# A change to a kernel

A Trainium2 kernel in Tile. Each change is traced through the code before it is run; then its result is given, and at the end why.

## The reference

~~~python
import numpy as np
import jax
import jax.numpy as jnp
def _softmax(x, axis=-1):
    return jax.nn.softmax(x, axis=axis)
def _gelu(x):
    return jax.nn.gelu(x, approximate=True)
def _silu(x):
    return jax.nn.silu(x)
def _sigmoid(x):
    return jax.nn.sigmoid(x)
def _layernorm(x, axis=-1, eps=1e-05):
    m = jnp.mean(x, axis=axis, keepdims=True)
    v = jnp.var(x, axis=axis, keepdims=True)
    return (x - m) / jnp.sqrt(v + eps)
def _scatter_add(tgt, idx, src, axis=0):
    return tgt.at[idx].add(src)
def _segment_sum(src, seg, n):
    return jax.ops.segment_sum(src, seg, n)
kernel_name = 'mk_xattn_ffn_d1_seqx_r2_cab811'
def setup_inputs(seed: int=0):
    np.random.seed(seed)
    _w = jnp.asarray
    def _rec_inputs():
        import jax
        import jax.numpy as jnp
        _rk = jax.random.key(seed)
        x = -0.0002928 + 1 * jax.random.normal(jax.random.fold_in(_rk, 1), (8, 100, 512), jnp.float32)
        _lenS = 100 - jax.random.randint(jax.random.fold_in(_rk, 7), (8,), 0, max(1, 100 // 4) + 1, jnp.int32)
        _lenS2 = 722 - jax.random.randint(jax.random.fold_in(_rk, 8), (8,), 0, max(1, 722 // 4) + 1, jnp.int32)
        _ctx_1024P = jax.random.normal(jax.random.fold_in(_rk, 11), (8, 16, 512), jnp.float32)
        _ctx_1024c = jax.random.dirichlet(jax.random.fold_in(_rk, 511), 0.3 * jnp.ones((16,), jnp.float32), (8, 722))
        _ctx_1024t = jnp.einsum('bsk,bkd->bsd', _ctx_1024c, _ctx_1024P)
        _ctx_1024t = _ctx_1024t * jax.lax.rsqrt(jnp.mean(jnp.square(_ctx_1024t)) + 1e-12) * 0.953939
        ctx_1024 = -1.39393e-06 + 0.999914 * (_ctx_1024t + 0.3 * jax.random.normal(jax.random.fold_in(_rk, 611), (8, 722, 512), jnp.float32))
        return (x, ctx_1024)
    x, ctx_1024 = _rec_inputs()
    def _L0_xattn_setup():
        import jax, jax.numpy as jnp
        import numpy as np
        D_MODEL = 512
        N_HEADS = 16
        HEAD_DIM = D_MODEL // N_HEADS
        def sparsemax(x):
            x = x - jnp.max(x, axis=-1, keepdims=True)
            zs = -jnp.sort(-x, axis=-1)
            L = x.shape[-1]
            rho = jnp.arange(1, L + 1, dtype=x.dtype)
            cssv = jnp.cumsum(zs, axis=-1) - 1.0
            support = zs > cssv / rho
            k = jnp.maximum(jnp.sum(support, axis=-1, keepdims=True), 1)
            tau = jnp.take_along_axis(cssv, k - 1, axis=-1) / k.astype(x.dtype)
            return jnp.clip(x - tau, 0.0)
        def _split_heads(x):
            B, L, _ = x.shape
            return x.reshape(B, L, N_HEADS, HEAD_DIM).transpose(0, 2, 1, 3)
        key = jax.random.key(seed)
        ks = jax.random.split(key, 11)
        B, L = (2, 1024)
        s = 0.02
        inp = {'q': jax.random.normal(ks[0], (B, L, D_MODEL), jnp.float32), 'k': jax.random.normal(ks[1], (B, L, D_MODEL), jnp.float32), 'v': jax.random.normal(ks[2], (B, L, D_MODEL), jnp.float32), 'Wq': jax.random.normal(ks[3], (D_MODEL, D_MODEL), jnp.float32) * s, 'bq': jnp.zeros((D_MODEL,), jnp.float32), 'Wk': jax.random.normal(ks[4], (D_MODEL, D_MODEL), jnp.float32) * s, 'bk': jnp.zeros((D_MODEL,), jnp.float32), 'Wv': jax.random.normal(ks[5], (D_MODEL, D_MODEL), jnp.float32) * s, 'bv': jnp.zeros((D_MODEL,), jnp.float32), 'Wo': jax.random.normal(ks[6], (D_MODEL, D_MODEL), jnp.float32) * s, 'bo': jnp.zeros((D_MODEL,), jnp.float32)}
        return inp
    _L0_xattn_all = _L0_xattn_setup()
    _L0_xattn_in = {k: v for k, v in _L0_xattn_all.items() if k in ('Wq', 'bq', 'Wk', 'bk', 'Wv', 'bv', 'Wo', 'bo')}
    del _L0_xattn_all
    def _L0_ffn_setup():
        import jax, jax.numpy as jnp
        import numpy as np
        INPUT_SIZE = 512
        OUTPUT_SIZE = 512
        key = jax.random.key(seed)
        kx, kt, kp, ktn, kpn = jax.random.split(key, 5)
        x = jax.random.normal(kx, (8, 1024, INPUT_SIZE), dtype=jnp.float32)
        theta = jax.random.normal(kt, (INPUT_SIZE, OUTPUT_SIZE), dtype=jnp.float32) * 0.02
        phi = jax.random.normal(kp, (INPUT_SIZE, OUTPUT_SIZE), dtype=jnp.float32) * 0.02
        theta_noise = jax.random.normal(ktn, (INPUT_SIZE, OUTPUT_SIZE), dtype=jnp.float32) * 0.01
        phi_noise = jax.random.normal(kpn, (INPUT_SIZE, OUTPUT_SIZE), dtype=jnp.float32) * 0.01
        return {'x': x, 'theta': theta, 'phi': phi, 'theta_noise': theta_noise, 'phi_noise': phi_noise}
    _L0_ffn_all = _L0_ffn_setup()
    _L0_ffn_in = {k: v for k, v in _L0_ffn_all.items() if k in ('theta', 'phi', 'theta_noise', 'phi_noise')}
    del _L0_ffn_all
    return {'x': x, 'ctx_1024': ctx_1024, 'L0_xattn_Wq': _L0_xattn_in['Wq'], 'L0_xattn_bq': _L0_xattn_in['bq'], 'L0_xattn_Wk': _L0_xattn_in['Wk'], 'L0_xattn_bk': _L0_xattn_in['bk'], 'L0_xattn_Wv': _L0_xattn_in['Wv'], 'L0_xattn_bv': _L0_xattn_in['bv'], 'L0_xattn_Wo': _L0_xattn_in['Wo'], 'L0_xattn_bo': _L0_xattn_in['bo'], 'L0_ffn_theta': _L0_ffn_in['theta'], 'L0_ffn_phi': _L0_ffn_in['phi'], 'L0_ffn_theta_noise': _L0_ffn_in['theta_noise'], 'L0_ffn_phi_noise': _L0_ffn_in['phi_noise']}
def reference(x, ctx_1024, L0_xattn_Wq, L0_xattn_bq, L0_xattn_Wk, L0_xattn_bk, L0_xattn_Wv, L0_xattn_bv, L0_xattn_Wo, L0_xattn_bo, L0_ffn_theta, L0_ffn_phi, L0_ffn_theta_noise, L0_ffn_phi_noise):
    import jax
    import jax.numpy as jnp
    def _L0_xattn_ref(q, k, v, Wq, bq, Wk, bk, Wv, bv, Wo, bo):
        import jax, jax.numpy as jnp
        import numpy as np
        D_MODEL = 512
        N_HEADS = 16
        HEAD_DIM = D_MODEL // N_HEADS
        def sparsemax(x):
            x = x - jnp.max(x, axis=-1, keepdims=True)
            zs = -jnp.sort(-x, axis=-1)
            L = x.shape[-1]
            rho = jnp.arange(1, L + 1, dtype=x.dtype)
            cssv = jnp.cumsum(zs, axis=-1) - 1.0
            support = zs > cssv / rho
            k = jnp.maximum(jnp.sum(support, axis=-1, keepdims=True), 1)
            tau = jnp.take_along_axis(cssv, k - 1, axis=-1) / k.astype(x.dtype)
            return jnp.clip(x - tau, 0.0)
        def _split_heads(x):
            B, L, _ = x.shape
            return x.reshape(B, L, N_HEADS, HEAD_DIM).transpose(0, 2, 1, 3)
        qh = _split_heads(q @ Wq + bq)
        kh = _split_heads(k @ Wk + bk)
        vh = _split_heads(v @ Wv + bv)
        scale = HEAD_DIM ** (-0.5)
        scores = jnp.einsum('bhqd,bhkd->bhqk', qh, kh) * scale
        attn = sparsemax(scores)
        out = jnp.einsum('bhqk,bhkd->bhqd', attn, vh)
        B, L = (q.shape[0], q.shape[1])
        out = out.transpose(0, 2, 1, 3).reshape(B, L, D_MODEL)
        return out @ Wo + bo
    def _L0_ffn_ref(x, theta, phi, theta_noise, phi_noise):
        import jax, jax.numpy as jnp
        import numpy as np
        INPUT_SIZE = 512
        OUTPUT_SIZE = 512
        real = jnp.einsum('bti,io->bto', x, jnp.cos(theta + theta_noise))
        imag = jnp.einsum('bti,io->bto', x, jnp.sin(phi + phi_noise))
        return jnp.sqrt(real * real + imag * imag)
    x = x + _L0_xattn_ref(_layernorm(x, axis=-1), ctx_1024, ctx_1024, L0_xattn_Wq, L0_xattn_bq, L0_xattn_Wk, L0_xattn_bk, L0_xattn_Wv, L0_xattn_bv, L0_xattn_Wo, L0_xattn_bo)
    x = x + _L0_ffn_ref(_layernorm(x, axis=-1), L0_ffn_theta, L0_ffn_phi, L0_ffn_theta_noise, L0_ffn_phi_noise)
    return x
~~~

## The kernel

This version passes the check below.

~~~python
import math
from contextlib import ExitStack
import concourse.bass as bass
import concourse.tile as tile
from concourse import mybir
from concourse.bass import ds
from concourse.masks import make_identity
from concourse._compat import with_exitstack
FP = mybir.dt.float32
I32 = mybir.dt.int32
AF = mybir.ActivationFunctionType
ALU = mybir.AluOpType
AX = mybir.AxisListType
PSUM = bass.MemoryType.PSUM
B, Q, S, DM = 8, 100, 722, 512
H, HD = 16, 32
P = 128
NG = DM // P
HG = P // HD
NR = HG * Q
NFULL = NR // P
LEFT = NR - NFULL * P
NT = NG * NFULL + 1
SH = S // 2
CK = 121
NC = 6
SP = CK * NC
GT = NFULL * 2 + 1
SCALE = HD ** -0.5
EPS = 1e-5
N_NEWTON = 5
N_NEWTON_ALL = 20
RESIDUAL = 4e-6
TWO_PI = 2.0 * math.pi
INV_2PI = 1.0 / TWO_PI
C1 = 6.28125
C2 = 1.93500518798828125e-3
C3 = TWO_PI - C1 - C2
MAGIC = 1.5 * 2.0 ** 23
@with_exitstack
def xattn_ffn(
    ctx: ExitStack,
    tc: tile.TileContext,
    x: bass.AP,
    ctxT: bass.AP,
    wq: bass.AP,
    bq: bass.AP,
    wk: bass.AP,
    bk: bass.AP,
    wv: bass.AP,
    bv: bass.AP,
    wo: bass.AP,
    bo: bass.AP,
    theta: bass.AP,
    phi: bass.AP,
    theta_noise: bass.AP,
    phi_noise: bass.AP,
    out: bass.AP,
):
    nc = tc.nc
    const = ctx.enter_context(tc.tile_pool(name="const", bufs=1))
    big = ctx.enter_context(tc.tile_pool(name="big", bufs=1))
    vpool = ctx.enter_context(tc.tile_pool(name="vpool", bufs=2))
    rows = ctx.enter_context(tc.tile_pool(name="rows", bufs=1))
    work = ctx.enter_context(tc.tile_pool(name="work", bufs=2))
    small = ctx.enter_context(tc.tile_pool(name="small", bufs=4))
    ps_sc = ctx.enter_context(tc.tile_pool(name="ps_sc", bufs=2, space=PSUM))
    ps_tr = ctx.enter_context(tc.tile_pool(name="ps_tr", bufs=1, space=PSUM))
    ps_m = ctx.enter_context(tc.tile_pool(name="ps_m", bufs=2, space=PSUM))
    ident = const.tile([P, P], FP, name="ident")
    make_identity(nc, ident)
    eps_t = const.tile([P, 1], FP, name="eps_t")
    nc.vector.memset(eps_t, EPS)
    half_pi = const.tile([P, 1], FP, name="half_pi")
    nc.vector.memset(half_pi, math.pi / 2)
    zero_b = const.tile([P, 1], FP, name="zero_b")
    nc.vector.memset(zero_b, 0.0)
    seg = const.tile([P, GT, 8], FP, name="seg")
    nc.vector.memset(seg, 1.0)
    nc.vector.memset(seg[:, :, 0:1], 0.0)
    inv_j = const.tile([P, GT, 8], FP, name="inv_j")
    for j in range(8):
        nc.vector.memset(inv_j[:, :, j : j + 1], 1.0 / (j + 1))
    resid = const.tile([P, B, NT], FP, name="resid")
    def load_w(w, name):
        t = const.tile([P, NG, DM], FP, name=name)
        nc.sync.dma_start(t, w.rearrange("(c p) f -> p c f", p=P))
        return t
    def load_bias_T(b, name):
        t = const.tile([P, NG], FP, name=name)
        nc.sync.dma_start(t, b)
        return t
    def load_bias_row(b, name):
        t = const.tile([P, DM], FP, name=name)
        nc.sync.dma_start(t, b.partition_broadcast(P))
        return t
    x_tiles = {}
    def load_x(b):
        x_t = rows.tile([Q, DM], FP, name="x_t", bufs=3)
        nc.sync.dma_start(x_t, x[ds(b, 1)].rearrange("o q d -> q (o d)"))
        return x_t
    def load_ctx(b):
        c_t = big.tile([P, NG, S], FP, name="c_t")
        nc.sync.dma_start(c_t, ctxT[ds(b, 1)].rearrange("o (c p) s -> p (o c) s", p=P))
        return c_t
    x_first = load_x(0)
    wq_sb = load_w(wq, "wq_sb")
    bq_sb = load_bias_T(bq, "bq_sb")
    c_first = load_ctx(0)
    wk_sb = load_w(wk, "wk_sb")
    bk_sb = load_bias_T(bk, "bk_sb")
    wv_sb = load_w(wv, "wv_sb")
    bv_sb = load_bias_row(bv, "bv_sb")
    bo_sb = load_bias_row(bo, "bo_sb")
    cos_sb = load_w(theta, "cos_sb")
    sin_sb = load_w(phi, "sin_sb")
    wo_sb = load_w(wo, "wo_sb")
    qb = const.tile([P, NG, NR + HD - LEFT], FP, name="qb")
    nc.gpsimd.memset(qb, 0.0)
    sbuf3 = [const.tile([P, GT, SP], FP, name=f"scores{i}") for i in range(3)]
    for t in sbuf3:
        nc.gpsimd.memset(t[:, :, S:], 0.0)
    def phases(w_sb, noise, quarter, bias_t, lo, hi):
        nv = noise.rearrange("(c p) f -> p c f", p=P)
        for c in range(NG):
            a = w_sb[:, c, :]
            n_t = work.tile([P, DM], FP, name="n_t")
            nc.sync.dma_start(n_t, nv[:, c, :])
            nc.gpsimd.tensor_tensor(a, a, n_t, ALU.add)
            nc.gpsimd.tensor_scalar(n_t, a, INV_2PI, quarter, ALU.mult, ALU.add)
            nc.gpsimd.tensor_scalar(n_t, n_t, MAGIC, 1.0, ALU.add, ALU.mult)
            nc.gpsimd.tensor_scalar(n_t, n_t, -MAGIC, -1.0, ALU.add, ALU.mult)
            for part in (C1, C2, C3):
                m_t = work.tile([P, DM], FP, name="m_t", bufs=1)
                nc.gpsimd.tensor_scalar(m_t, n_t, part, 1.0, ALU.mult, ALU.mult)
                nc.gpsimd.tensor_tensor(a, a, m_t, ALU.add)
            nc.gpsimd.tensor_scalar(a, a, hi, lo, ALU.min, ALU.max)
        for c in range(NG):
            nc.scalar.activation(w_sb[:, c, :], w_sb[:, c, :], AF.Sin, bias=bias_t)
    def layernorm(x_t):
        st = small.tile([Q, 6], FP, name="st")
        nc.vector.bn_stats(st, x_t)
        mv = small.tile([Q, 2], FP, name="mv")
        nc.vector.bn_aggr(mv, st)
        sd = small.tile([Q, 1], FP, name="sd")
        nc.scalar.activation(sd, mv[:, 1:2], AF.Sqrt, bias=eps_t[:Q])
        rs = small.tile([Q, 1], FP, name="rs")
        nc.vector.reciprocal(rs, sd)
        h_t = rows.tile([Q, DM], FP, name="h_t")
        nc.vector.tensor_scalar(h_t, x_t, mv[:, 0:1], rs, ALU.subtract, ALU.mult)
        pt = ps_m.tile([P, NG, P], FP, name="pm")
        for c in range(NG):
            nc.tensor.transpose(pt[:, c, :Q], h_t[:, c * P : (c + 1) * P], ident[:Q, :Q])
        hT = work.tile([P, NG, Q], FP, name="hT", bufs=1)
        nc.scalar.copy(hT, pt[:, :, :Q])
        return hT
    def prep(b, st, load=True):
        def loads():
            if load:
                st["x"] = load_x(b)
                st["c"] = load_ctx(b)
        def queries():
            hT = layernorm(st["x"])
            nc.gpsimd.tensor_tensor(st["x"], st["x"], bo_sb[:Q], ALU.add)
            pq = ps_m.tile([P, NG, P], FP, name="pm")
            for g in range(NG):
                for c in range(NG):
                    nc.tensor.matmul(
                        pq[:, g, :Q],
                        lhsT=wq_sb[:, c, g * P : (g + 1) * P],
                        rhs=hT[:, c, :],
                        start=(c == 0),
                        stop=(c == NG - 1),
                    )
            for j in range(HG):
                r = slice(j * HD, (j + 1) * HD)
                nc.vector.tensor_tensor(
                    qb[r, :, j * Q : (j + 1) * Q],
                    pq[r, :, :Q],
                    bq_sb[r, :, None].to_broadcast([HD, NG, Q]),
                    ALU.add,
                )
        def keys(g):
            if g == 0:
                st["k"] = big.tile([P, NG, S], FP, name="k_t")
            pk = ps_sc.tile([P, 2, 512], FP, name="psc")
            for i in range(2):
                for c in range(NG):
                    nc.tensor.matmul(
                        pk[:, i, :SH],
                        lhsT=wk_sb[:, c, g * P : (g + 1) * P],
                        rhs=st["c"][:, c, i * SH : (i + 1) * SH],
                        start=(c == 0),
                        stop=(c == NG - 1),
                    )
            nc.scalar.activation(
                st["k"][:, g, :].rearrange("p (i s) -> p i s", i=2),
                pk[:, :, :SH],
                AF.Identity,
                bias=bk_sb[:, g : g + 1],
            )
        def values(c):
            if c == 0:
                st["v"] = vpool.tile([P, NC, DM], FP, name="v_t")
            n = min(CK, S - c * CK)
            pv = ps_m.tile([P, DM], FP, name="pm")
            for k in range(NG):
                nc.tensor.matmul(
                    pv[:n],
                    lhsT=st["c"][:, k, c * CK : c * CK + n],
                    rhs=wv_sb[:, k, :],
                    start=(k == 0),
                    stop=(k == NG - 1),
                )
            nc.vector.tensor_tensor(st["v"][:n, c, :], pv[:n], bv_sb[:n], ALU.add)
        pieces = [loads, queries]
        pieces += [lambda g=g: keys(g) for g in range(NG)]
        pieces += [lambda c=c: values(c) for c in range(NC)]
        return pieces
    def tiles_of(half):
        t = [(g, c) for g in (2 * half, 2 * half + 1) for c in range(NFULL)]
        return t + [(None, NFULL)] if half else t
    def fill_tile(st, gr, i):
        g, c = gr["tiles"][i]
        psc = ps_sc.tile([P, 2, 512], FP, name="psc")
        for k in range(2):
            if g is not None:
                nc.tensor.matmul(
                    psc[:, k, :SH],
                    lhsT=qb[:, g, c * P : (c + 1) * P],
                    rhs=st["k"][:, g, k * SH : (k + 1) * SH],
                    start=True,
                    stop=True,
                )
            else:
                for gg in range(NG):
                    nc.tensor.matmul(
                        psc[gg * HD : (gg + 1) * HD, k, :SH],
                        lhsT=qb[:, gg, NFULL * P : NFULL * P + HD],
                        rhs=st["k"][:, gg, k * SH : (k + 1) * SH],
                        start=True,
                        stop=True,
                    )
        top = gr["top"]
        nc.vector.max(top[:, i, :], psc[:, :, :SH])
        m_t = small.tile([P, 1], FP, name="m1")
        nc.vector.tensor_scalar(m_t, top[:, i, 0:1], SCALE, None, ALU.mult)
        nc.scalar.activation(
            gr["y"][:, i, :S].rearrange("p (k s) -> p k s", k=2),
            psc[:, :, :SH],
            AF.Identity,
            bias=m_t,
            scale=-SCALE,
        )
    def new_group(half, buf):
        return {
            "tiles": tiles_of(half),
            "y": sbuf3[buf],
            "top": small.tile([P, GT, 8], FP, name="top"),
        }
    def start_group(gr):
        n = len(gr["tiles"])
        top = gr["top"]
        y8 = small.tile([P, GT, 8], FP, name="y8")
        nc.vector.tensor_tensor(
            y8[:, :n], top[:, :n, 0:1].to_broadcast([P, n, 8]), top[:, :n], ALU.subtract
        )
        cs = small.tile([P, GT, 8], FP, name="cs")
        nc.vector.tensor_tensor_scan(
            cs[:, :n].rearrange("p t j -> p (t j)"),
            seg[:, :n].rearrange("p t j -> p (t j)"),
            y8[:, :n].rearrange("p t j -> p (t j)"),
            0.0,
            ALU.mult,
            ALU.add,
        )
        nc.vector.tensor_scalar(cs[:, :n], cs[:, :n], SCALE, 1.0, ALU.mult, ALU.add)
        nc.vector.tensor_tensor(cs[:, :n], cs[:, :n], inv_j[:, :n], ALU.mult)
        u = small.tile([P, GT], FP, name="u")
        nc.vector.tensor_reduce(u[:, :n], cs[:, :n], AX.X, ALU.min)
        gr["u"] = u
    def newton(gr):
        n = len(gr["tiles"])
        u = gr["u"]
        s_t = small.tile([P, GT], FP, name="s_t")
        n_t = small.tile([P, GT], FP, name="cnt")
        for i in range(n):
            y = gr["y"][:, i, :S]
            ja = work.tile([P, S], FP, name="ja", bufs=1)
            nc.scalar.activation(
                ja, y, AF.Relu, bias=u[:, i : i + 1], scale=-1.0, accum_out=s_t[:, i : i + 1]
            )
            jv = work.tile([P, S], FP, name="jv", bufs=1)
            nc.vector.tensor_scalar(
                jv, y, u[:, i : i + 1], None, ALU.is_lt, ALU.add, accum_out=n_t[:, i : i + 1]
            )
        r = small.tile([P, GT], FP, name="r")
        nc.vector.reciprocal(r[:, :n], n_t[:, :n])
        d = small.tile([P, GT], FP, name="d")
        nc.vector.scalar_tensor_tensor(
            d[:, :n], s_t[:, :n], -1.0, r[:, :n], ALU.add, ALU.mult
        )
        u2 = small.tile([P, GT], FP, name="u")
        nc.vector.tensor_tensor(u2[:, :n], u[:, :n], d[:, :n], ALU.subtract)
        gr["u"] = u2
    def weights_tile(gr, i, sums):
        y = gr["y"][:, i, :]
        nc.scalar.activation(
            y[:, :S],
            y[:, :S],
            AF.Relu,
            bias=gr["u"][:, i : i + 1],
            scale=-1.0,
            accum_out=sums,
        )
        ptr = ps_tr.tile([P, 2, 512], FP, name="ptr")
        for c in range(NC):
            nc.tensor.transpose(
                ptr[:CK, c // 3, (c % 3) * P : (c % 3 + 1) * P],
                y[:, c * CK : (c + 1) * CK],
                ident,
            )
        aT = work.tile([P, NC, P], FP, name="aT")
        nc.vector.tensor_copy(
            aT[:CK].rearrange("p (k c) r -> p k (c r)", k=2), ptr[:CK, :, : 3 * P]
        )
        return aT
    def values_tile(st, gr, i, aT):
        g, c = gr["tiles"][i]
        oT = st["oT"]
        def product(dst, gg, lo, n):
            for k in range(NC):
                m = min(CK, S - k * CK)
                nc.tensor.matmul(
                    dst,
                    lhsT=st["v"][:m, k, gg * P : (gg + 1) * P],
                    rhs=aT[:m, k, lo : lo + n],
                    start=(k == 0),
                    stop=(k == NC - 1),
                )
        last = HG - 1
        if g is None:
            po = ps_m.tile([P, NG, P], FP, name="pm")
            for gg in range(NG):
                product(po[:, gg, :LEFT], gg, gg * HD, LEFT)
            nc.scalar.copy(oT[last * HD :, :, Q - LEFT :], po[last * HD :, :, :LEFT])
            return
        if c == 0:
            gr["po"] = ps_m.tile([P, DM], FP, name="pm")
        po = gr["po"]
        product(po[:, c * P : (c + 1) * P], g, 0, P)
        if c == NFULL - 1:
            for j in range(HG):
                n = Q if j < last else Q - LEFT
                nc.scalar.copy(
                    oT[j * HD : (j + 1) * HD, g, :n],
                    po[j * HD : (j + 1) * HD, j * Q : j * Q + n],
                )
    def tail(b, st):
        def residual():
            py = ps_m.tile([P, DM], FP, name="pm")
            for g in range(NG):
                nc.tensor.matmul(
                    py[:Q],
                    lhsT=st["oT"][:, g, :],
                    rhs=wo_sb[:, g, :],
                    start=(g == 0),
                    stop=(g == NG - 1),
                )
            nc.vector.tensor_tensor(st["x"], py[:Q], st["x"], ALU.add)
        def norm():
            st["hT"] = layernorm(st["x"])
        def ffn():
            sq = []
            for w_sb in (cos_sb, sin_sb):
                pr = ps_m.tile([P, DM], FP, name="pm")
                for c in range(NG):
                    nc.tensor.matmul(
                        pr[:Q],
                        lhsT=st["hT"][:, c, :],
                        rhs=w_sb[:, c, :],
                        start=(c == 0),
                        stop=(c == NG - 1),
                    )
                s_t = rows.tile([Q, DM], FP, name="sq", bufs=3)
                nc.scalar.activation(s_t, pr[:Q], AF.Square)
                sq.append(s_t)
            st["sq"] = sq
        def result():
            a, s_t = st["sq"]
            nc.gpsimd.tensor_tensor(a, a, s_t, ALU.add)
            nc.scalar.activation(a, a, AF.Sqrt)
            nc.gpsimd.tensor_tensor(a, a, st["x"], ALU.add)
            nc.gpsimd.dma_start(out[ds(b, 1)].rearrange("o q d -> q (o d)"), a)
        return [residual, norm, ffn, result]
    def fill_half(st, gr, prev=None):
        n = len(gr["tiles"])
        fin = finish_steps(*prev) if prev else []
        for k in range(max(n, len(fin))):
            if k < len(fin):
                fin[k]()
            if k < n:
                fill_tile(st, gr, k)
        start_group(gr)
    def finish_steps(b, st, gr, first):
        n = len(gr["tiles"])
        hold = {}
        def step(i):
            if i < n:
                hold[i] = weights_tile(gr, i, resid[:, b, first + i : first + i + 1])
            if i > 0:
                values_tile(st, gr, i - 1, hold.pop(i - 1))
        return [lambda i=i: step(i) for i in range(n + 1)]
    nA = len(tiles_of(0))
    st = {"x": x_first, "c": c_first}
    for piece in prep(0, st, load=False):
        piece()
    grA, grB = new_group(0, 0), new_group(1, 1)
    fill_half(st, grA)
    fill_half(st, grB)
    todo = [
        lambda: phases(cos_sb, theta_noise, 0.25, half_pi, -4.7123884, 1.5707960),
        lambda: phases(sin_sb, phi_noise, 0.0, zero_b, -3.1415925, 3.1415925),
    ]
    for b in range(B):
        nxt = {}
        if b + 1 < B:
            todo += prep(b + 1, nxt)
        slots = 2 * N_NEWTON
        done = 0
        for k in range(slots):
            newton((grA, grB)[k % 2])
            want = -(-len(todo) * (k + 1) // slots)
            while done < want:
                todo[done]()
                done += 1
        st["oT"] = work.tile([P, NG, Q], FP, name="oT")
        if b + 1 < B:
            nA_, nB_ = new_group(0, (2 * b + 2) % 3), new_group(1, (2 * b + 3) % 3)
            fill_half(nxt, nA_, (b, st, grA, 0))
            fill_half(nxt, nB_, (b, st, grB, nA))
        else:
            for f in finish_steps(b, st, grA, 0) + finish_steps(b, st, grB, nA):
                f()
        todo = tail(b, st)
        if b + 1 < B:
            st, grA, grB = nxt, nA_, nB_
    for piece in todo:
        piece()
_ARGS = [
    "x", "ctx_1024", "L0_xattn_Wq", "L0_xattn_bq", "L0_xattn_Wk", "L0_xattn_bk", "L0_xattn_Wv",
    "L0_xattn_bv", "L0_xattn_Wo", "L0_xattn_bo", "L0_ffn_theta", "L0_ffn_phi",
    "L0_ffn_theta_noise", "L0_ffn_phi_noise",
]
def kernel(**inputs):
    import numpy as np
    import concourse.bacc as bacc
    from concourse.bass_utils import run_bass_kernel_spmd
    nc = bacc.Bacc("TRN2", target_bir_lowering=False, num_devices=1)
    arrays, args = {}, []
    for name in _ARGS:
        a = np.asarray(inputs[name])
        if name == "ctx_1024":
            a = a.transpose(0, 2, 1)
        elif name in ("L0_xattn_bq", "L0_xattn_bk"):
            a = a.reshape(NG, P).T
        a = np.ascontiguousarray(a)
        arrays[f"in_{name}"] = a
        args.append(
            nc.dram_tensor(f"in_{name}", a.shape, mybir.dt.from_np(a.dtype), kind="ExternalInput").ap()
        )
    args.append(nc.dram_tensor("out_0", (B, Q, DM), FP, kind="ExternalOutput").ap())
    with tile.TileContext(nc) as tc:
        xattn_ffn(tc, *args)
    r = run_bass_kernel_spmd(nc, [arrays], core_ids=[0])
    return r.results[0]["out_0"]
~~~

## The check

Each version is built for the chip and then run in the instruction-level simulator with its race detector on. The run must end, and the outputs must be finite and agree with the reference within bounds. A version can fail by a data race, a semaphore race, a deadlock, NaN or inf, wrong values, a read of memory that it has not written, or a refusal by the build. The simulator fills memory that was never written with NaN and refuses most reads of bytes that still belong to an earlier tile. Tile gives a tile its slot at its first write; tiles of one tag take their slots in the order in which the code first writes them, while other ready work may be reordered; a deadlock over slots is found when the kernel is built.

## Change 1, to the kernel above

~~~diff
--- before.py
+++ after.py
@@ -8,6 +8,8 @@
 from concourse._compat import with_exitstack
 FP = mybir.dt.float32
 I32 = mybir.dt.int32
+BF = mybir.dt.bfloat16
+U8 = mybir.dt.uint8
 AF = mybir.ActivationFunctionType
 ALU = mybir.AluOpType
 AX = mybir.AxisListType
@@ -60,7 +62,7 @@
     nc = tc.nc
     const = ctx.enter_context(tc.tile_pool(name="const", bufs=1))
     big = ctx.enter_context(tc.tile_pool(name="big", bufs=1))
-    vpool = ctx.enter_context(tc.tile_pool(name="vpool", bufs=2))
+    vpool = ctx.enter_context(tc.tile_pool(name="vpool", bufs=3))
     rows = ctx.enter_context(tc.tile_pool(name="rows", bufs=1))
     work = ctx.enter_context(tc.tile_pool(name="work", bufs=2))
     small = ctx.enter_context(tc.tile_pool(name="small", bufs=4))
@@ -115,23 +117,24 @@
     cos_sb = load_w(theta, "cos_sb")
     sin_sb = load_w(phi, "sin_sb")
     wo_sb = load_w(wo, "wo_sb")
-    qb = const.tile([P, NG, NR + HD - LEFT], FP, name="qb")
-    nc.gpsimd.memset(qb, 0.0)
-    sbuf3 = [const.tile([P, GT, SP], FP, name=f"scores{i}") for i in range(3)]
-    for t in sbuf3:
+    qb = [const.tile([P, 2, NR + HD - LEFT], FP, name=f"qb{i}") for i in range(2)]
+    for t in qb:
+        nc.gpsimd.memset(t, 0.0)
+    scores = [const.tile([P, GT, SP], FP, name=f"scores{i}") for i in range(3)]
+    for t in scores:
         nc.gpsimd.memset(t[:, :, S:], 0.0)
     def phases(w_sb, noise, quarter, bias_t, lo, hi):
         nv = noise.rearrange("(c p) f -> p c f", p=P)
         for c in range(NG):
             a = w_sb[:, c, :]
-            n_t = work.tile([P, DM], FP, name="n_t")
+            n_t = rows.tile([P, DM], FP, name="n_t", tag="sq", bufs=2)
             nc.sync.dma_start(n_t, nv[:, c, :])
             nc.gpsimd.tensor_tensor(a, a, n_t, ALU.add)
             nc.gpsimd.tensor_scalar(n_t, a, INV_2PI, quarter, ALU.mult, ALU.add)
             nc.gpsimd.tensor_scalar(n_t, n_t, MAGIC, 1.0, ALU.add, ALU.mult)
             nc.gpsimd.tensor_scalar(n_t, n_t, -MAGIC, -1.0, ALU.add, ALU.mult)
             for part in (C1, C2, C3):
-                m_t = work.tile([P, DM], FP, name="m_t", bufs=1)
+                m_t = rows.tile([P, DM], FP, name="m_t", tag="sq", bufs=2)
                 nc.gpsimd.tensor_scalar(m_t, n_t, part, 1.0, ALU.mult, ALU.mult)
                 nc.gpsimd.tensor_tensor(a, a, m_t, ALU.add)
             nc.gpsimd.tensor_scalar(a, a, hi, lo, ALU.min, ALU.max)
@@ -151,75 +154,76 @@
         pt = ps_m.tile([P, NG, P], FP, name="pm")
         for c in range(NG):
             nc.tensor.transpose(pt[:, c, :Q], h_t[:, c * P : (c + 1) * P], ident[:Q, :Q])
-        hT = work.tile([P, NG, Q], FP, name="hT", bufs=1)
+        hT = work.tile([P, NG, Q], FP, name="hT")
         nc.scalar.copy(hT, pt[:, :, :Q])
         return hT
-    def prep(b, st, load=True):
-        def loads():
-            if load:
-                st["x"] = load_x(b)
-                st["c"] = load_ctx(b)
-        def queries():
-            hT = layernorm(st["x"])
-            nc.gpsimd.tensor_tensor(st["x"], st["x"], bo_sb[:Q], ALU.add)
-            pq = ps_m.tile([P, NG, P], FP, name="pm")
-            for g in range(NG):
-                for c in range(NG):
-                    nc.tensor.matmul(
-                        pq[:, g, :Q],
-                        lhsT=wq_sb[:, c, g * P : (g + 1) * P],
-                        rhs=hT[:, c, :],
-                        start=(c == 0),
-                        stop=(c == NG - 1),
-                    )
-            for j in range(HG):
-                r = slice(j * HD, (j + 1) * HD)
-                nc.vector.tensor_tensor(
-                    qb[r, :, j * Q : (j + 1) * Q],
-                    pq[r, :, :Q],
-                    bq_sb[r, :, None].to_broadcast([HD, NG, Q]),
-                    ALU.add,
-                )
-        def keys(g):
-            if g == 0:
-                st["k"] = big.tile([P, NG, S], FP, name="k_t")
-            pk = ps_sc.tile([P, 2, 512], FP, name="psc")
-            for i in range(2):
-                for c in range(NG):
-                    nc.tensor.matmul(
-                        pk[:, i, :SH],
-                        lhsT=wk_sb[:, c, g * P : (g + 1) * P],
-                        rhs=st["c"][:, c, i * SH : (i + 1) * SH],
-                        start=(c == 0),
-                        stop=(c == NG - 1),
-                    )
-            nc.scalar.activation(
-                st["k"][:, g, :].rearrange("p (i s) -> p i s", i=2),
-                pk[:, :, :SH],
-                AF.Identity,
-                bias=bk_sb[:, g : g + 1],
-            )
-        def values(c):
-            if c == 0:
-                st["v"] = vpool.tile([P, NC, DM], FP, name="v_t")
-            n = min(CK, S - c * CK)
-            pv = ps_m.tile([P, DM], FP, name="pm")
-            for k in range(NG):
+    def loads(b, st):
+        st["x"] = load_x(b)
+        st["c"] = load_ctx(b)
+    def norm(st):
+        st["hT"] = layernorm(st["x"])
+        nc.gpsimd.tensor_tensor(st["x"], st["x"], bo_sb[:Q], ALU.add)
+    def queries(st, half):
+        pq = ps_m.tile([P, NG, P], FP, name="pm")
+        for k in range(2):
+            g = 2 * half + k
+            for c in range(NG):
                 nc.tensor.matmul(
-                    pv[:n],
-                    lhsT=st["c"][:, k, c * CK : c * CK + n],
-                    rhs=wv_sb[:, k, :],
-                    start=(k == 0),
-                    stop=(k == NG - 1),
-                )
-            nc.vector.tensor_tensor(st["v"][:n, c, :], pv[:n], bv_sb[:n], ALU.add)
-        pieces = [loads, queries]
-        pieces += [lambda g=g: keys(g) for g in range(NG)]
-        pieces += [lambda c=c: values(c) for c in range(NC)]
-        return pieces
+                    pq[:, k, :Q],
+                    lhsT=wq_sb[:, c, g * P : (g + 1) * P],
+                    rhs=st["hT"][:, c, :],
+                    start=(c == 0),
+                    stop=(c == NG - 1),
+                )
+        for j in range(HG):
+            r = slice(j * HD, (j + 1) * HD)
+            nc.vector.tensor_tensor(
+                qb[half][r, :, j * Q : (j + 1) * Q],
+                pq[r, :2, :Q],
+                bq_sb[r, 2 * half : 2 * half + 2, None].to_broadcast([HD, 2, Q]),
+                ALU.add,
+            )
+    def keys(st, g):
+        if g % 2 == 0:
+            st["k", g // 2] = big.tile([P, 2, S], FP, name=f"k_t{g // 2}")
+        pk = ps_sc.tile([P, 2, 512], FP, name="psc")
+        for i in range(2):
+            for c in range(NG):
+                nc.tensor.matmul(
+                    pk[:, i, :SH],
+                    lhsT=wk_sb[:, c, g * P : (g + 1) * P],
+                    rhs=st["c"][:, c, i * SH : (i + 1) * SH],
+                    start=(c == 0),
+                    stop=(c == NG - 1),
+                )
+        nc.scalar.activation(
+            st["k", g // 2][:, g % 2, :].rearrange("p (i s) -> p i s", i=2),
+            pk[:, :, :SH],
+            AF.Identity,
+            bias=bk_sb[:, g : g + 1],
+        )
+    def values(st, c):
+        if c == 0:
+            st["v"] = vpool.tile([P, NC, DM], FP, name="v_t")
+        n = min(CK, S - c * CK)
+        pv = ps_m.tile([P, DM], FP, name="pm")
+        for k in range(NG):
+            nc.tensor.matmul(
+                pv[:n],
+                lhsT=st["c"][:, k, c * CK : c * CK + n],
+                rhs=wv_sb[:, k, :],
+                start=(k == 0),
+                stop=(k == NG - 1),
+            )
+        nc.vector.tensor_tensor(st["v"][:n, c, :], pv[:n], bv_sb[:n], ALU.add)
+    def prep(b, st, half):
+        ks = [lambda g=g: keys(st, g) for g in (2 * half, 2 * half + 1)]
+        if half == 0:
+            return [lambda: norm(st), lambda: queries(st, 0), *ks]
+        return [lambda: queries(st, 1), *ks] + [lambda c=c: values(st, c) for c in range(NC)]
     def tiles_of(half):
         t = [(g, c) for g in (2 * half, 2 * half + 1) for c in range(NFULL)]
-        return t + [(None, NFULL)] if half else t
+        return [(None, NFULL), *t] if half else t
     def fill_tile(st, gr, i):
         g, c = gr["tiles"][i]
         psc = ps_sc.tile([P, 2, 512], FP, name="psc")
@@ -227,8 +231,8 @@
             if g is not None:
                 nc.tensor.matmul(
                     psc[:, k, :SH],
-                    lhsT=qb[:, g, c * P : (c + 1) * P],
-                    rhs=st["k"][:, g, k * SH : (k + 1) * SH],
+                    lhsT=qb[g // 2][:, g % 2, c * P : (c + 1) * P],
+                    rhs=st["k", g // 2][:, g % 2, k * SH : (k + 1) * SH],
                     start=True,
                     stop=True,
                 )
@@ -236,8 +240,8 @@
                 for gg in range(NG):
                     nc.tensor.matmul(
                         psc[gg * HD : (gg + 1) * HD, k, :SH],
-                        lhsT=qb[:, gg, NFULL * P : NFULL * P + HD],
-                        rhs=st["k"][:, gg, k * SH : (k + 1) * SH],
+                        lhsT=qb[gg // 2][:, gg % 2, NFULL * P :],
+                        rhs=st["k", gg // 2][:, gg % 2, k * SH : (k + 1) * SH],
                         start=True,
                         stop=True,
                     )
@@ -255,17 +259,17 @@
     def new_group(half, buf):
         return {
             "tiles": tiles_of(half),
-            "y": sbuf3[buf],
-            "top": small.tile([P, GT, 8], FP, name="top"),
+            "y": scores[buf],
+            "top": small.tile([P, GT, 8], FP, name="top", bufs=2),
         }
     def start_group(gr):
         n = len(gr["tiles"])
         top = gr["top"]
-        y8 = small.tile([P, GT, 8], FP, name="y8")
+        y8 = small.tile([P, GT, 8], FP, name="y8", bufs=1)
         nc.vector.tensor_tensor(
             y8[:, :n], top[:, :n, 0:1].to_broadcast([P, n, 8]), top[:, :n], ALU.subtract
         )
-        cs = small.tile([P, GT, 8], FP, name="cs")
+        cs = small.tile([P, GT, 8], FP, name="cs", bufs=2)
         nc.vector.tensor_tensor_scan(
             cs[:, :n].rearrange("p t j -> p (t j)"),
             seg[:, :n].rearrange("p t j -> p (t j)"),
@@ -281,28 +285,29 @@
         gr["u"] = u
     def newton(gr):
         n = len(gr["tiles"])
-        u = gr["u"]
         s_t = small.tile([P, GT], FP, name="s_t")
-        n_t = small.tile([P, GT], FP, name="cnt")
-        for i in range(n):
-            y = gr["y"][:, i, :S]
-            ja = work.tile([P, S], FP, name="ja", bufs=1)
+        n_t = small.tile([P, GT], FP, name="n_t")
+        def sums(i):
+            y, u = gr["y"][:, i, :S], gr["u"][:, i : i + 1]
+            ja = work.tile([P, S], BF, name="ja", bufs=1)
             nc.scalar.activation(
-                ja, y, AF.Relu, bias=u[:, i : i + 1], scale=-1.0, accum_out=s_t[:, i : i + 1]
-            )
-            jv = work.tile([P, S], FP, name="jv", bufs=1)
+                ja, y, AF.Relu, bias=u, scale=-1.0, accum_out=s_t[:, i : i + 1]
+            )
+            jv = work.tile([P, S], U8, name="jv", bufs=1)
             nc.vector.tensor_scalar(
-                jv, y, u[:, i : i + 1], None, ALU.is_lt, ALU.add, accum_out=n_t[:, i : i + 1]
-            )
-        r = small.tile([P, GT], FP, name="r")
-        nc.vector.reciprocal(r[:, :n], n_t[:, :n])
-        d = small.tile([P, GT], FP, name="d")
-        nc.vector.scalar_tensor_tensor(
-            d[:, :n], s_t[:, :n], -1.0, r[:, :n], ALU.add, ALU.mult
-        )
-        u2 = small.tile([P, GT], FP, name="u")
-        nc.vector.tensor_tensor(u2[:, :n], u[:, :n], d[:, :n], ALU.subtract)
-        gr["u"] = u2
+                jv, y, u, None, ALU.is_lt, ALU.add, accum_out=n_t[:, i : i + 1]
+            )
+        def update():
+            r = small.tile([P, GT], FP, name="r")
+            nc.vector.reciprocal(r[:, :n], n_t[:, :n])
+            d = small.tile([P, GT], FP, name="d")
+            nc.vector.scalar_tensor_tensor(
+                d[:, :n], s_t[:, :n], -1.0, r[:, :n], ALU.add, ALU.mult
+            )
+            u = small.tile([P, GT], FP, name="u")
+            nc.vector.tensor_tensor(u[:, :n], gr["u"][:, :n], d[:, :n], ALU.subtract)
+            gr["u"] = u
+        return [lambda i=i: sums(i) for i in range(n)] + [update]
     def weights_tile(gr, i, sums):
         y = gr["y"][:, i, :]
         nc.scalar.activation(
@@ -368,21 +373,20 @@
                     stop=(g == NG - 1),
                 )
             nc.vector.tensor_tensor(st["x"], py[:Q], st["x"], ALU.add)
-        def norm():
-            st["hT"] = layernorm(st["x"])
         def ffn():
+            hT = layernorm(st["x"])
             sq = []
             for w_sb in (cos_sb, sin_sb):
                 pr = ps_m.tile([P, DM], FP, name="pm")
                 for c in range(NG):
                     nc.tensor.matmul(
                         pr[:Q],
-                        lhsT=st["hT"][:, c, :],
+                        lhsT=hT[:, c, :],
                         rhs=w_sb[:, c, :],
                         start=(c == 0),
                         stop=(c == NG - 1),
                     )
-                s_t = rows.tile([Q, DM], FP, name="sq", bufs=3)
+                s_t = rows.tile([Q, DM], FP, name="s_t", tag="sq", bufs=2)
                 nc.scalar.activation(s_t, pr[:Q], AF.Square)
                 sq.append(s_t)
             st["sq"] = sq
@@ -392,60 +396,73 @@
             nc.scalar.activation(a, a, AF.Sqrt)
             nc.gpsimd.tensor_tensor(a, a, st["x"], ALU.add)
             nc.gpsimd.dma_start(out[ds(b, 1)].rearrange("o q d -> q (o d)"), a)
-        return [residual, norm, ffn, result]
-    def fill_half(st, gr, prev=None):
+        return [residual, ffn, result]
+    def fill(st, gr):
         n = len(gr["tiles"])
-        fin = finish_steps(*prev) if prev else []
-        for k in range(max(n, len(fin))):
-            if k < len(fin):
-                fin[k]()
-            if k < n:
-                fill_tile(st, gr, k)
-        start_group(gr)
-    def finish_steps(b, st, gr, first):
+        return [lambda i=i: fill_tile(st, gr, i) for i in range(n)] + [lambda: start_group(gr)]
+    def finish(st, gr, sums):
         n = len(gr["tiles"])
-        hold = {}
-        def step(i):
+        held = {}
+        def piece(i):
+            if "oT" not in st:
+                st["oT"] = work.tile([P, NG, Q], FP, name="oT")
             if i < n:
-                hold[i] = weights_tile(gr, i, resid[:, b, first + i : first + i + 1])
+                held[i] = weights_tile(gr, i, sums(i))
             if i > 0:
-                values_tile(st, gr, i - 1, hold.pop(i - 1))
-        return [lambda i=i: step(i) for i in range(n + 1)]
-    nA = len(tiles_of(0))
-    st = {"x": x_first, "c": c_first}
-    for piece in prep(0, st, load=False):
-        piece()
-    grA, grB = new_group(0, 0), new_group(1, 1)
-    fill_half(st, grA)
-    fill_half(st, grB)
-    todo = [
-        lambda: phases(cos_sb, theta_noise, 0.25, half_pi, -4.7123884, 1.5707960),
-        lambda: phases(sin_sb, phi_noise, 0.0, zero_b, -3.1415925, 3.1415925),
-    ]
-    for b in range(B):
-        nxt = {}
+                values_tile(st, gr, i - 1, held.pop(i - 1))
+        return [lambda i=i: piece(i) for i in range(n + 1)]
+    def run(*lists):
+        at = [((i + 0.5) / len(l), n, i) for n, l in enumerate(lists) for i in range(len(l))]
+        for _, n, i in sorted(at):
+            lists[n][i]()
+    NH = 2 * B
+    sts = [{} for _ in range(B)]
+    sts[0] = {"x": x_first, "c": c_first}
+    groups = {}
+    FIRST = 2
+    def updates(s, lo, hi):
+        if s not in groups:
+            return []
+        gr, made = groups[s], {}
+        def piece(k, i):
+            if i == 0:
+                made[k] = newton(gr)
+            made[k][i]()
+        n = len(gr["tiles"]) + 1
+        return [[lambda k=k, i=i: piece(k, i) for i in range(n)] for k in range(lo, hi)]
+    def filling(s):
+        if s >= NH:
+            return []
+        groups[s] = new_group(s % 2, s % 3)
+        return fill(sts[s // 2], groups[s])
+    def finishing(s):
+        if s not in groups:
+            return []
+        b, h = divmod(s, 2)
+        at = h * len(tiles_of(0))
+        return finish(sts[b], groups[s], lambda i: resid[:, b, at + i : at + i + 1])
+    run(prep(0, sts[0], 0) + prep(0, sts[0], 1))
+    run(filling(0))
+    for s in range(NH + 2):
+        b, h = divmod(s, 2)
+        pieces = []
+        if s == 0:
+            pieces += [
+                lambda: phases(cos_sb, theta_noise, 0.25, half_pi, -4.7123884, 1.5707960),
+                lambda: phases(sin_sb, phi_noise, 0.0, zero_b, -3.1415925, 3.1415925),
+            ]
+        if h == 0 and b >= 2:
+            pieces += tail(b - 2, sts[b - 2])
         if b + 1 < B:
-            todo += prep(b + 1, nxt)
-        slots = 2 * N_NEWTON
-        done = 0
-        for k in range(slots):
-            newton((grA, grB)[k % 2])
-            want = -(-len(todo) * (k + 1) // slots)
-            while done < want:
-                todo[done]()
-                done += 1
-        st["oT"] = work.tile([P, NG, Q], FP, name="oT")
-        if b + 1 < B:
-            nA_, nB_ = new_group(0, (2 * b + 2) % 3), new_group(1, (2 * b + 3) % 3)
-            fill_half(nxt, nA_, (b, st, grA, 0))
-            fill_half(nxt, nB_, (b, st, grB, nA))
-        else:
-            for f in finish_steps(b, st, grA, 0) + finish_steps(b, st, grB, nA):
-                f()
-        todo = tail(b, st)
-        if b + 1 < B:
-            st, grA, grB = nxt, nA_, nB_
-    for piece in todo:
+            if h == 0:
+                loads(b + 1, sts[b + 1])
+            pieces += prep(b + 1, sts[b + 1], h)
+        old, new = updates(s - 1, FIRST, N_NEWTON), updates(s, 0, FIRST)
+        turns = []
+        while old or new:
+            turns += (old.pop(0) if len(old) > len(new) else new.pop(0))
+        run(finishing(s - 2), filling(s + 1), turns, pieces)
+    for piece in tail(B - 1, sts[B - 1]):
         piece()
 _ARGS = [
     "x", "ctx_1024", "L0_xattn_Wq", "L0_xattn_bq", "L0_xattn_Wk", "L0_xattn_bk", "L0_xattn_Wv",
~~~

### Trace

1. Hunks in order.
   - Dtype names `BF` and `U8`. `vpool` goes from 2 to 3 buffers.
   - `qb` becomes two [P,2,416] tiles; `sbuf3` is renamed `scores` (still 3 buffers).
   - `n_t`/`m_t` of `phases` move to `rows`, tag "sq", 2 buffers. `hT` gets 2 buffers.
   - `prep` is split by half, with `norm`, `queries`, `keys`, `values`; `k_t0` and `k_t1` replace `k_t`.
   - `tiles_of(1)` puts the (None, 3) tile first; `fill_tile` indexes the split tiles.
   - `top`, `y8`, `cs` get 2, 1, 2 buffers. `newton` returns pieces; `ja` is bf16, `jv` uint8.
   - The tail has three pieces; `fill`, `finish`, `run` and a loop over s = 0..17 replace the batch loop.

2. Space is close to the limit, so in bytes per partition with 32-byte padding.
   - const: 512 + 96 + 448 + 416 + 49152 + 64 + 4096 + 6656 + 3·20352 = 122496.
   - big: 11552 + 2·5792 = 23136. vpool: 36864. rows: 6144 + 2048 + 4096 = 12288.
   - work: 3200 + 1472 + 736 + 6144 + 3200 = 14752.
   - small: 448 + 224 + 448 + 640 + 640 = 2400.
   - Total 211936, against about 208 KiB = 212992 in the Trainium skill's SBUF page. It fits, by about 1,000. PSUM is 4 + 2 + 2 = 8 banks.

3. Are the narrow outputs legal? `ja` and `jv` lie in SBUF and are scratch; `s_t` and `n_t` are fp32. The Trainium skill's activation-table page says the accumulator adds fp32 results. A 0/1 mask is exact in uint8. No fault here.

4. Can tag "sq" with 2 slots jam? `n_t` holds one slot. Each `m_t` takes the other, freed by `nc.gpsimd.tensor_tensor(a, a, m_t, ALU.add)`. The third `m_t` ends the life of `n_t`, so the next chunk's DMA finds a slot. Slots come from a free pool, so `m_t` need not rotate onto the live `n_t`. In `ffn` two `s_t` live until `result`, with no third in between. Closed.

5. Does `x_t` with 3 buffers jam? At s=2b, `loads(b + 1, ...)` precedes `tail(b - 2)`, with x(b-2), x(b-1), x(b) still live. The DMA for x(b+1) waits for `result` of b-2. That tail needs oT(b-2), complete at s=2b-1, and nothing of x(b+1); `norm` of b+1 comes after `result` in `pieces`. Other ready work may go ahead of the waiting load, so there is no cycle.

6. Other lifetimes.
   - v(b+1) is first written at s=2b+1, when v(b-1) has its last finishing and v(b) is live: 3 slots, enough.
   - oT(b) starts at s=2b+2 and is read at 2b+4, beside oT(b+1): 2.
   - `u`: groups s-2, s-1, s and one new tile: 4. `start_group(s+1)` stands at about .93, after the last `weights_tile` of s-2 at about .8, so again 4.
   - `pm`: one slot for a held `po`, the other for single users. `aT`: i and i+1, 2 slots.

7. Do split `qb` and `k_t` keep the None tile right? It reads both halves, and is piece 0 of `filling(2b+1)`, position .5/8 = .0625 at s=2b. `queries(st, 0)` of b+1 stands at 4.5/7 = .643 (b≥2), 1.5/4 = .375 (b=1), 3.5/6 = .583 (b=0). `keys` follow. The overwrite of qb[0] and k_t0 comes after the read. At s=2b+1, `filling(2b+2)` reads only half 0, while `prep(..., 1)` writes half 1. Closed.

8. Do the updates cover each group? Group s gets k=0,1 in iteration s and k=2,3,4 in iteration s+1, five in all, and is finished in iteration s+2. `piece(k, 0)` creates the list, and entries run in order. Loop end: s=16 finishes 14, s=17 finishes 15, then `tail(7)`. Closed.

9. Does the rotation of `scores` hold? `groups[s] = new_group(s % 2, s % 3)` gives `filling(s + 1)` buffer (s+1)%3. `finishing(s - 2)` has (s-2)%3, the same buffer. Both go into one `run(finishing(s - 2), filling(s + 1), turns, pieces)`. So safety needs `weights_tile` i to be traced before `fill_tile` i. At s=2: group 0 is finished from `scores0`, group 3 is filled into `scores0`.

10. Positions are `(i + 0.5) / len(l)`.
    - Group 0 has 6 tiles, so `finish` returns 7 pieces: .0714, .2143, .3571, .5, .6429, .7857, .9286.
    - Group 3 has 7 tiles, so `fill` returns 8 pieces: .0625, .1875, .3125, .4375, .5625, .6875, .8125, .9375.
    - For i=0, .0625 < .0714: `fill_tile` 0 comes first. The same holds for every i through 5. List index n breaks only ties, and there are none here.

11. Effect at s=2, tile 0. `fill_tile` writes `gr["y"][:, 0, :S]` with group 3's scores. Then `weights_tile` of group 0 reads that slot with group 0's `u`, and writes `relu(u - y)` in place. Group 0 thus gets weights from batch 1's scores. Group 3 is left holding group 0's weight rows in place of its distances, mostly zeros. Its Newton passes then count nearly all 722 keys and drive `u` toward roughly 1/722, a nearly uniform weighting. Both groups are damaged.

12. Odd s, for contrast (s=3): group 1 has 8 finishing pieces, first .0625; group 4 has 7 filling pieces, first .0714. The reader is ahead for every i, so that direction is sound. The overwrite recurs at s=2, 4, ..., 14, damaging groups 0, 2, ..., 12 and 3, 5, ..., 15. Only 1 and 14 escape.

13. Is it a race or NaN instead? Both accesses go through the same const tile, so Tile derives dependencies in traced order: the fill is ordered before the read, merely in the wrong order. There is no unordered pair. The bytes were written, and the const tile is never released. Counts stay positive, because zeros lie below a positive `u`, so `reciprocal(n_t)` stays finite, and the tail's square roots take sums of squares. The values are finite.

14. Size: a large share of the heads in every batch attend with another batch's scores or nearly uniform weights. `residual` and `ffn` carry that into `out`. This is not rounding, though the bounds are not printed. Space and slots close, so the first failure met is the comparison: the inverted order in step 10, certain on every schedule.

Verdict before the run: it gives wrong values (chance of passing: 4 in 100).

### Result

The version produced NaN or inf.

~~~text
NonfiniteError: r_1511 has 61 nonfinite elements, 6.8080357142857135%
~~~

## Trying a fix

Step 10's inversion holds; step 13's finiteness does not. r_1511's 61 of 896 = 128·7 elements fit the None tile's 64 zero-query rows: y is overwritten by group 0's u, likely at least 1/8 in 61, so none is_lt the starting u of 1/8, and reciprocal of count 0 is inf.

~~~diff
--- before.py
+++ after.py
@@ -462,5 +462,7 @@
         while old or new:
             turns += (old.pop(0) if len(old) > len(new) else new.pop(0))
-        run(finishing(s - 2), filling(s + 1), turns, pieces)
+        fin, fil = finishing(s - 2), filling(s + 1)
+        swap = [f for k in range(GT + 1) for f in fin[k : k + 1] + fil[k : k + 1]]
+        run(swap, turns, pieces)
     for piece in tail(B - 1, sts[B - 1]):
         piece()
~~~

Each finishing piece k now precedes filling piece k, so the weights and transposes of a tile are traced before its overwrite, for lengths 7 and 8 alike. Slices also cover empty lists. The None fill stands at .1, still before queries; start_group stays after the last weights_tile, so four u slots suffice. No space is added. Left over are the bounds with the bf16 and uint8 scratch outputs, and a changed slot schedule. Chance of passing: 89 in 100.

The patched version passed the check.

The run confirms the repair: with the weights of tile k traced before its refill, the outputs are finite and agree with the reference. It does not confirm which group or rows held the 61 elements; the patched version was not run on a chip. The patch cures the fault. It gives up independent spreading of `finishing` and `filling`, which now share one list.

## Why change 1 failed

Tile orders conflicting accesses to one tile as they were traced, so each slice `[:, i, :]` of a reused `scores` buffer is safe only if its last reader is traced before its next writer. Before the change the rotation gave this: `nA_` took the buffer that neither `grA` nor `grB` held, and `nB_` took that of `grA`, whose finishing steps had all been traced. A chip would be harmed (not run), since the compiled order itself overwrites live scores.

The trace in hindsight. Step 13 went wrong: "Counts stay positive, because zeros lie below a positive `u`". Step 11 had said "mostly zeros", and step 13 treated it as true of every row. Neither looked at the rows that the zeroed columns of `qb` produce. The diff moved their tile to index 0 with `return [(None, NFULL), *t] if half else t`; at index 6 it would lie beyond the six tiles that `weights_tile` rewrites for an even group. `qb[gg // 2][:, gg % 2, NFULL * P :]` takes 32 columns, of which LEFT = 16 hold queries. With y = 0, `scale=-1.0` and the old group's `u` as bias, such a row becomes a positive constant, not zeros. Step 11's "count nearly all 722 keys" therefore fails as well for each such row whose constant is at least the starting `u` of 1/8: it counts none.

Step 14's choice of a value mismatch as first failure falls with it. Steps 9, 10 and 12 hold on recount, as do the byte sum and the slot counts.

To carry over. When lists of different length are merged by fractional position, compare positions for each pair that shares a buffer. If stale data then reaches a count that is inverted, work the padded rows with numbers before calling the result finite.
